# A change to a kernel

A Trainium2 kernel in raw Bass. Each change is traced through the code before it is run; then its result is given, and at the end why.

## The inputs

From the reference program:

~~~python
kernel_name = 'mk_macaron_d2_jaxref_r8_36fe85'
~~~

The reference program's inputs, by name, type and shape:

~~~text
L0_attn_x: float32 [8, 256, 128]
L0_attn_Wq: float32 [128, 128]
L0_attn_bq: float32 [128]
L0_attn_Wk: float32 [128, 128]
L0_attn_bk: float32 [128]
L0_attn_Wv: float32 [128, 128]
L0_attn_bv: float32 [128]
L0_attn_Wo: float32 [128, 128]
L0_attn_bo: float32 [128]
L0_attn_Wd: float32 [64, 64]
L0_attn_bd: float32 [64]
L0_attn_Wg: float32 [64, 128]
L0_attn_bg: float32 [64]
L0_attn_Wgp: float32 [128, 64]
L0_attn_bgp: float32 [128]
L0_ffn_gate_w: float32 [128, 8]
L0_ffn_dense_1_w: float32 [8, 512, 128]
L0_ffn_dense_1_b: float32 [8, 512]
L0_ffn_dense_2_w: float32 [8, 128, 256]
L0_ffn_dense_2_b: float32 [8, 128]
L1_attn_source_embedding: float32 [256, 128]
L1_attn_value_embedding: float32 [256, 128]
L1_attn_Wq: float32 [128, 1024]
L1_attn_bq: float32 [1024]
L1_attn_Wk: float32 [128, 1024]
L1_attn_bk: float32 [1024]
L1_attn_Wv: float32 [128, 1024]
L1_attn_bv: float32 [1024]
L1_attn_Wo: float32 [1024, 128]
L1_attn_bo: float32 [128]
L1_attn_ln_g: float32 [128]
L1_attn_ln_b: float32 [128]
L1_ffn_W1: float32 [8, 256, 128]
L1_ffn_b1: float32 [8, 256]
L1_ffn_W2: float32 [8, 128, 256]
L1_ffn_b2: float32 [8, 128]
L1_ffn_Wg: float32 [8, 128]
L1_ffn_bg: float32 [8]
~~~

## The kernel

This version passes the check below. Parts that the changes do not touch are left out, as marked.

~~~python
from contextlib import ExitStack
import numpy as np
import concourse.bass as bass
from concourse import mybir
P = 128
F32 = mybir.dt.float32
BF16 = mybir.dt.bfloat16
U32 = mybir.dt.uint32
ALU = mybir.AluOpType
ACT = mybir.ActivationFunctionType
B, S, D = 8, 256, 128
T = B * S
# ... lines 13 to 25 left out
GT = 3 * CT
BS = 256
NBLK = (2 * GT * P - E) // BS + E
CAP = GT * P
AREAS = E * CAP // BS + NBLK - 2 * GT * P // BS
AHEAD_T, AHEAD_F, SLOTS, XSLOTS = 3, 2, 8, 6
GY, YSLOTS = 8, 4
# ... lines 33 to 48 left out
def build(nc, packed, packed_b, x_in, out):
    ctx = ExitStack()
    with ctx:
# ... lines 52 to 57 left out
        def after(e, s, n):
            if n > 0:
                e.wait_ge(s, n)
# ... lines 61 to 90 left out
        yg = sb("yg", 2 * GY * D)
# ... lines 92 to 101 left out
        idf, eq, O = sb("idf", 2 * NT), sb("eq", 2 * NT * E), sb("O", GT * E, BF16)
# ... lines 103 to 105 left out
        pos, posk, posf = sb("pos", GT * E), sb("posk", 2 * GT * E), sb("posf", 2 * GT)
        posu = [sb(f"posu{n}", 2 * GT, U32) for n in range(2)]
        offs, posg = sb("offs", 4 * E), [sb(f"posg{n}", 2 * GT, U32) for n in range(2)]
        delta, bsum, gd = sb("delta", E), sb("bsum", NBLK), sb("gd", 2 * GT)
# ... lines 110 to 159 left out
        s_sc = sem("s_sc")
# ... lines 161 to 163 left out
        s_g = [sem(f"s_g{n}") for n in range(GY)]
# ... lines 165 to 796 left out
        def act_xn(e, m):
            e.wait_ge(R["rstd"], m.q + 1)
            after(e, s_sc, 16 * 2 * GT * m.scattered)
# ... lines 800 to 861 left out
        def act_block_store(e, g, n):
            b = g.first + n
            e.wait_ge(M["ye"], b + 1)
            if n == 0:
                after(e, M["x"], GT * g.i)
# ... lines 867 to 1191 left out
        def stats_steps(e, m):
# ... lines 1193 to 1198 left out
            elif m.stage == 2:
                e.wait_ge(M["x"], GT * S1.i + S1.order.index(m.c * CT + CT - 1) + 1)
# ... lines 1201 to 1295 left out
        def place_part_steps(e, m):
# ... lines 1297 to 1310 left out
            e.tensor_reduce(three(posf[:, :], GT)[:, :, to], posk[:, 0:2 * CT * E].rearrange("p (j t e) -> p j t e", j=2, e=E),
# ... lines 1312 to 1314 left out
            e.tensor_copy(three(posu[g.p][:, :], GT)[:, :, to], three(posf[:, :], GT)[:, :, to]).then_inc(M["posu"], 1)
# ... lines 1316 to 1318 left out
        def place_end_steps(e, g):
# ... lines 1320 to 1364 left out
            for j in range(2):
                i = e.tensor_tensor(three(posk[:, j * GT * E:(j + 1) * GT * E], E), three(eq[:, j * NT * E:j * NT * E + GT * E], E),
                                    rows_of(delta[:, :], GT, E), ALU.mult)
# ... lines 1368 to 1436 left out
        def combine_steps(e, g, ts):
            for t in ts:
                y, m = t % GY * 2 * D, g.order[t]
                e.wait_ge(s_g[t % GY], 32 * (g.i * (2 if t % GY < GT - GY else 1) + t // GY + 1))
                e.scalar_tensor_tensor(out=x[:, g.tile(m)], in0=yg[:, y:y + D], scalar=pw[g.p][:, m:m + 1],
                                       in1=x[:, g.tile(m)], op0=ALU.mult, op1=ALU.add).then_inc(M["xa"], 1)
            for t in ts:
                y, m = t % GY * 2 * D + D, g.order[t]
                yield
                e.wait_ge(M["xa"], GT * g.i + t + 1)
# ... lines 1447 to 1584 left out
        COMBINE_A0 = {5 + 2 * t: t for t in range(GT)}
# ... lines 1586 to 1626 left out
        def dve_a1_norm(e, c):
            if c == 0:
                e.wait_ge(F["x"], D2.x0 + E)
            else:
                e.wait_ge(M["x"], GT * S2.i + CT * c)
# ... lines 1632 to 1782 left out
            if j == 8:
                dve_stats(e, p1)
            elif j == 12:
                dve_choice(e, p1)
            elif j == 15:
                dve_stats(e, p2)
        def dve_beside_d2(e, j):
            p1, p2, p3 = S2.parts
            if j == 0:
                dve_stats(e, p3)
                dve_top2(e, D2.m)
            elif j == 2:
                dve_choice(e, D2.m)
            elif j == 3:
                dve_top2(e, p2)
                dve_comb(e, D2)
            elif j == 4:
                dve_choice(e, p2)
                dve_place_part(e, p2)
            elif j == 7:
                dve_top2(e, p3)
            elif j == 8:
                dve_choice(e, p3)
            elif j == 9:
                dve_place_part(e, p3)
                dve_place_end(e, S2)
            elif j == 12:
                dve_b2(e, D2)
        def dve_beside_s2(e, n):
            if 1 <= n < FB + 3:
                dve_a1_key(e, n - 1)
            if n == 1:
                dve_a1_norm(e, 0)
            elif n == NBLK - 8:
                dve_a1_xn(e, 0)
            elif n >= NBLK - 4 and n < NBLK - 1:
                dve_a1_step(e, n - NBLK)
        def dve_beside_s3(e, n):
            if n == 0:
                dve_a1_tail(e, NC - 1)
            elif n == 1:
                dve_a1_end(e, NC - 1)
            elif n == 2:
                dve_stats(e, D3.m)
            elif n == 8:
                dve_top2(e, D3.m)
            elif n == 10:
                dve_choice(e, D3.m)
                dve_comb(e, D3)
            elif n == 15:
                dve_b2(e, D3)
        COMBINE_D3 = {7: (0,), 9: (1,), 11: (2, 3), 13: (4,), 15: (5,), 17: (6, 7), 19: (8, 9, 10, 11)}
        def dve_beside_d3(e, j):
            if j in COMBINE_D3:
                for t in COMBINE_D3[j]:
                    dve_combine(e, S3, (t,))
        def vector_program(e):
            dve_setup(e)
            dve_stats(e, D0.m)
            dve_xn(e, D0.m)
            dve_stats(e, S0.parts[0])
            dve_dense(e, D0, dve_beside_d0)
            dve_blocks(e, S0, dve_beside_s0)
            dve_a0(e)
            dve_blocks(e, S1, dve_beside_s1)
            dve_dense(e, D1, dve_beside_d1)
            dve_dense(e, D2, dve_beside_d2)
            dve_blocks(e, S2, dve_beside_s2)
            ends = place_end_steps(e, S3)
            for p in range(-1, PAIRS):
                dve_a1_step(e, p, ends)
            for _ in ends:
                pass
            dve_blocks(e, S3, dve_beside_s3)
            dve_dense(e, D3, dve_beside_d3)
        def pool_rstd(e, m):
            r = rstdM[m.q % 4]
            e.wait_ge(R["mv"], m.q + 1)
            e.tensor_tensor(r[:, 0:CT], r[:, CT:], mhalf[:, :], ALU.pow).then_inc(R["veps"], 1)
            e.wait_ge(R["veps"], m.q + 1)
# ... lines 1863 to 1868 stand in the diff
            for i in range(lo, hi):
                t, k = i // 2, i % 2
                if g is S0 and t % CT == 0 and k == 0:
                    e.wait_ge(s_fill[t // CT], 16 if t // CT < 2 else 32)
# ... lines 1873 to 1878 stand in the diff
                e.wait_ge(M["posu"], g.posg_done())
                for n in range(YSLOTS):
                    e.wait_ge(s_ys[n], 16 * ((g.first + NBLK + YSLOTS - 1 - n) // YSLOTS))
            for i in range(lo, hi):
                t, k = i // 2, i % 2
                if k == 0:
                    after(e, M["x"], GT * g.i + max(t - GY + 1, 0))
# ... lines 1886 to 1891 stand in the diff
            e.tensor_scalar(rstd[:, CT:CT + 2], mv[:, 1:4:2], LN_EPS, None, ALU.add).then_inc(A["veps"], 1)
            e.wait_ge(A["veps"], b + 1)
            e.tensor_tensor(rstd[:, 0:2], rstd[:, CT:CT + 2], mhalf[:, 0:2], ALU.pow).then_inc(A["rstd"], 1)
            e.wait_ge(A["rstd"], b + 1)
            e.tensor_tensor(rstd[:, 2:4], mv[:, 0:4:2], rstd[:, 0:2], ALU.mult).then_inc(A["nmr"], 1)
            e.wait_ge(A["nmr"], 2 * b + 1)
            e.tensor_scalar(rstd[:, 2:4], rstd[:, 2:4], -1.0, None, ALU.mult).then_inc(A["nmr"], 1)
        def pool_a0_negm(e, a):
            m = m8s[:, a % 4 * 16 * ROUNDS:(a % 4 + 1) * 16 * ROUNDS].rearrange("p (n k) -> p n k", n=2)
            e.wait_ge(A["tk"], a * TK + 2)
            after(e, A["e"], a - 1)
            e.tensor_scalar(negm[:, a % 2 * 2:a % 2 * 2 + 2], m[:, :, 0], -DH0 ** -0.5, None, ALU.mult).then_inc(A["negm"], 1)
        def pool_a0(e):
            for a in range(8 * B):
                b, r = a // 8, a % 8
                if b > 0 and b + 1 < B and r == 0:
                    pool_a0_rstd(e, b + 1)
                if a in NORM_A0:
                    pool_rstd(e, S1.parts[NORM_A0[a]])
                pool_a0_negm(e, a)
                if a < 8 * B - 1:
                    any_select(e, a)
                if a == 0:
                    pool_a0_rstd(e, 1)
                elif a <= 2:
                    pool_gather(e, S0, 2 * a - 2, 2 * a)
                elif a <= 2 * GT - 2:
                    pool_gather(e, S0, a + 1, a + 2)
                if a in SCATTER_A0:
                    pool_scatter(e, S1, *SCATTER_A0[a])
        def pool_a1_rstd(e, c):
            e.wait_ge(C["mv"], c + 1)
            e.tensor_scalar(rstd[:, CT:2 * CT], mv[:, 1:2 * CT:2], LN_EPS, None, ALU.add).then_inc(C["veps"], 1)
            e.wait_ge(C["veps"], c + 1)
            e.tensor_tensor(rstd[:, 0:CT], rstd[:, CT:2 * CT], mhalf[:, 0:CT], ALU.pow).then_inc(C["rstd"], 1)
        def row(name):
            return cst(name, 0, D).unsqueeze(1).to_broadcast([P, CT, D])
        def rows4(a):
            return a.rearrange("p (q d) -> p q d", q=CT)
        def pool_a1_keep(e, c):
            e.wait_ge(C["xn"], c + 1)
            after(e, C["x"], c - 1)
            e.tensor_tensor(rows4(zacc[c % 2][:, :]), rows4(xn[:, :]), row("a1_bo"), ALU.add)
            to = rows4(x[:, chunk(ORDER[c])])
            e.tensor_tensor(to, to, row("a1_b"), ALU.add).then_inc(C["keep"], 1)
        def pool_a1_end(e, c):
            e.wait_ge(C["mv2"], c + 1)
            after(e, C["x"], c)
            e.tensor_scalar(rstd2[:, CT:2 * CT], mv2[:, 1:2 * CT:2], LN_EPS2, None, ALU.add).then_inc(C["end"], 1)
            e.wait_ge(C["end"], 3 * c + 1)
            e.tensor_tensor(rstd2[:, 0:CT], rstd2[:, CT:2 * CT], mhalf[:, 0:CT], ALU.pow).then_inc(C["end"], 1)
        def beat_d1(e, t):
            e.wait_ge(F["h"], D1.j0 + t + 1)
        def beat_first_pairs(e, t):
            after(e, C["PV"], 2 * t)
        def beat_d3(e, t):
            e.wait_ge(F["h"], D3.j0 + min(t + 2, 2 * E))
        def gpsimd_program(e):
            e.memset(qn[:, 0:ZEROS], 0.0).then_inc(s_zero, 1)
            e.wait_ge(s_mhalf, 1)
            for m in [D0.m] + S0.parts:
                pool_rstd(e, m)
            pool_scatter(e, S0)
            pool_a0_rstd(e, 0)
            pool_a0(e)
            pool_scatter(e, S1, SCATTERED_A0)
            pool_rstd(e, D1.m)
            pool_gather(e, S1, 0, 14, beat_d1)
            pool_rstd(e, S2.parts[0])
            pool_gather(e, S1, 14, beat=beat_d1)
            pool_rstd(e, D2.m)
            pool_scatter(e, S2, 0, 4)
            pool_rstd(e, S2.parts[1])
            pool_scatter(e, S2, 4, 7)
            pool_rstd(e, S2.parts[2])
            pool_scatter(e, S2, 7)
            pool_a1_rstd(e, 0)
            pool_a1_keep(e, 0)
            pool_gather(e, S2, 0, 2 * CT, beat_first_pairs)
            pool_a1_rstd(e, 1)
# ... lines 1972 to 2007 left out
        def sync_blocks(e, g):
            e.wait_ge(M["map"], 2 * g.i + 2)
            if g is S3:
                e.wait_ge(s_sc, 16 * 2 * GT * (g.i + 1))
            for n in range(NBLK):
# ... lines 2013 to 2017 left out
                if n == FIRST_X - 1:
                    first = [rows_at(e, g, k) for k in range(FIRST_X)]
                    e.wait_ge(s_sc, 16 * 2 * GT * (g.i + 1))
# ... lines 2021 to 2028 left out
        def _(e):
# ... lines 2030 to 2090 left out
            def store(t, n):
                e.wait_ge(M["x"], GT * S3.i + t + n)
# ... lines 2093 to 2188 left out
~~~

## The check

Each version is built for the chip and then run in the instruction-level simulator with its race detector on. The run must end, and the outputs must be finite and agree with the reference within bounds. A version can fail by a data race, a semaphore race, a deadlock, NaN or inf, wrong values, a read of memory that it has not written, or a refusal by the build. The simulator fills memory that was never written with NaN and refuses most reads of bytes that still belong to an earlier tile.

## Change 1, to the kernel above

~~~diff
--- before.py
+++ after.py
@@ -1863,6 +1863,14 @@
             e.tensor_tensor(r[:, CT:], mvM[m.q % 4][:, 0:2 * CT:2], r[:, 0:CT], ALU.mult).then_inc(R["rstd"], 1)
         def at(pos_, t, k):
             return bass.IndirectOffsetOnAxis(ap=pos_[:, k * GT + t:k * GT + t + 1], axis=0)
+        FLIGHT_S, FLIGHT_G = 2, 2
+        def scatters_landed(e, g, i):
+            after(e, s_sc, 16 * (2 * GT * g.i + i))
+        def gather_landed(e, g, i):
+            if i >= 0:
+                t, k = i // 2, i % 2
+                uses = g.i * (2 if t % GY < GT - GY else 1) + t // GY
+                e.wait_ge(s_g[t % GY], 16 * (2 * uses + k + 1))
         def pool_scatter(e, g, lo=0, hi=2 * GT, beat=None):
             if lo == 0:
                 after(e, M["bT"], NBLK * g.i)
@@ -1873,6 +1881,7 @@
                 e.wait_ge(M["posu"], g.parts[t // CT].nth_posu)
                 if beat and k == 0:
                     beat(e, t)
+                scatters_landed(e, g, i + 1 - FLIGHT_S)
                 e.indirect_dma_start(xsc[:, :], at(posu[g.p], t, k), xnS[:, g.tile(t)], None).then_inc(s_sc, 16)
         def pool_gather(e, g, lo=0, hi=2 * GT, beat=None):
             if lo == 0:
@@ -1886,6 +1895,7 @@
                     if beat:
                         beat(e, t)
                 y = (t % GY * 2 + k) * D
+                gather_landed(e, g, i - FLIGHT_G)
                 e.indirect_dma_start(yg[:, y:y + D], None, ys[:, :], at(posg[g.p], g.order[t], k)).then_inc(s_g[t % GY], 16)
         def pool_a0_rstd(e, b):
             e.wait_ge(A["mv"], b + 1)
~~~

### Trace

1. The hunks.
 - Hunk 1 adds `FLIGHT_S, FLIGHT_G = 2, 2`, `scatters_landed` (waits on `s_sc`) and `gather_landed` (waits on `s_g[t % GY]`).
 - Hunk 2 calls `scatters_landed(e, g, i + 1 - FLIGHT_S)` before each scatter from `xnS` to `xsc`.
 - Hunk 3 calls `gather_landed(e, g, i - FLIGHT_G)` before each gather from `ys` into `yg`.
 - No tensor, shape or DMA operand changes; only waits on the Pool queue are added.

2. Constants. `COMBINE_D3` covers tiles 0 to 11, and `GT = 3 * CT`, so GT = 12 and CT = 4. GY = 8 makes GT - GY = 4, and a group has 24 scatters and 24 gathers. `GT`, `GY`, `s_sc`, `s_g` and `after` are all bound above the new helpers.

3. Does the scatter wait ever ask for more than has been issued? Before scatter i of group g the value is 16 * (24 * g.i + i - 1), with 24 * g.i + i scatters issued.
 - S0, i = 0: n = -16, skipped by `if n > 0`.
 - S0, i = 1: n = 0, skipped.
 - S0, i = 2: n = 16, with two issued.
 - S0, i = 12: n = 176, with twelve issued.
 - S0, i = 23: n = 352, with 23 issued.
 - S1, i = 0: n = 368, with 24 issued.

 Every value is reachable from earlier instructions on the same queue, so these waits cannot hang.

4. Which increments can meet the scatter wait? At S0, i = 2, scatters 0 and 1 have both been issued by `.then_inc(s_sc, 16)`, and no wait between them orders their completions: the wait at i = 1 is skipped. The wait is for 16 out of a possible 32. The Trainium skill's DMA page says each of the 16 engines posts its own +1, and that when two DMAs in flight share one semaphore, a wait for an earlier one's count can pass on early increments of the later one. So 16 can come from scatter 0, from scatter 1, or from a mixture. The semaphore does not identify the scatter that landed.

5. Does a neighbouring wait close this? The printed lines ahead of the second and third scatter are `M["posu"]`, which is incremented by a vector copy, the optional `beat`, and for S0 `s_fill` at `t % CT == 0 and k == 0`. None waits for a scatter. S0 is called as `pool_scatter(e, S0)` without a beat. The ambiguity therefore remains, and it recurs at i = 3: wait 32 with scatters 0 to 2 issued, where passing at i = 2 proved neither 0 nor 1 complete.

6. How do the existing waits on `s_sc` differ? `act_xn` waits `16 * 2 * GT * m.scattered`, and `sync_blocks` waits `16 * 2 * GT * (g.i + 1)`. These are whole-group totals. A total of everything issued so far needs every increment, whereas the new values are one scatter short of the issued total.

7. Gather counts. For i = 2 the helper gets 0: t = 0, k = 0, uses = 0, value 16 on `s_g[0]`. For i = 3 it gets 1: value 32. For i = 18 it gets 16: t = 8, k = 0, uses = 1, value 48. For i = 23 it gets 21: t = 10, k = 1, uses = 1, `s_g[2]` at 64. These agree with `combine_steps`, whose 32 * (uses + 1) uses the same factor of 2 for slots 0 to 3. For g.i = 1, slot 0 starts at 64, matching two earlier uses. All are reachable.

8. Is the gather wait for k = 0 unambiguous? At i = 2, gathers 0 and 1 have both been issued on `s_g[0]`, one for each k. Value 16 can come from either, so the defect is the same. The k = 1 waits ask for the whole of what was issued on that slot and are sound. At i = 18 the value 48 on `s_g[0]` again faces two outstanding gathers, those of t = 8.

9. Could the ambiguous waits corrupt data? `combine_steps` still waits the full 32 multiples, and block readers still wait the group total. No data consumer depends on the partial counts; the new waits only throttle. Values should stay right, and no memory order is removed. The damage is confined to the semaphore ordering itself.

10. Weighing. The first fault met is the S0 scatter at i = 2, waiting for 16 on `s_sc` with two unordered scatters outstanding. It is present on every schedule, because the program text issues both before the wait. A race detector that follows increments should report it. The remaining doubt is whether the detector treats DMAs of one Pool queue as completing in order; the Trainium skill denies such an order. The forecast is a semaphore race.

Verdict before the run: it fails with a semaphore race (chance of passing: 21 in 100).

### Result

The version failed with a semaphore race.

~~~text
SemaphoreRace: Pool (I-2482) waits for semaphore $151 s_sc >= 16, which can be met by Pool (I-2474) (incremented it to 16) and also by Pool (I-2478) (incremented it to 32): on hardware the wait may pass after either.
~~~

## Trying a fix

Step 4 found it: I-2482 waits `s_sc` >= 16, while I-2474 (to 16) and I-2478 (to 32) are scatters 0 and 1. Step 8's gather waits share it. Each wait must count everything issued on its semaphore; waiting once per pair does so and keeps the limit of two.

~~~diff
--- before.py
+++ after.py
@@ -1882,5 +1882,6 @@
                 if beat and k == 0:
                     beat(e, t)
-                scatters_landed(e, g, i + 1 - FLIGHT_S)
+                if i % FLIGHT_S == 0:
+                    scatters_landed(e, g, i)
                 e.indirect_dma_start(xsc[:, :], at(posu[g.p], t, k), xnS[:, g.tile(t)], None).then_inc(s_sc, 16)
         def pool_gather(e, g, lo=0, hi=2 * GT, beat=None):
@@ -1896,5 +1897,6 @@
                         beat(e, t)
                 y = (t % GY * 2 + k) * D
-                gather_landed(e, g, i - FLIGHT_G)
+                if i % FLIGHT_G == 0:
+                    gather_landed(e, g, i - 1)
                 e.indirect_dma_start(yg[:, y:y + D], None, ys[:, :], at(posg[g.p], g.order[t], k)).then_inc(s_g[t % GY], 16)
         def pool_a0_rstd(e, b):
~~~

Before scatter 2 the wait becomes 32, the sum of both scatters issued; before each later even scatter it is again the full total, across groups too. Before gather 2 it is 32 on `s_g[0]`, and before gather 18 it is 64, both full slot totals. Every count comes from earlier DMAs on the Pool queue, so no deadlock is added. The main remaining risk is a left-out use of either semaphore that breaks these counts. Chance of passing: 91 in 100.

The patched version passed the check.

The run confirms that waits for the full issued total, taken once per pair, pass the check; it was not run on a chip. The patch cures the fault and keeps two in flight within a group. It gives up some overlap: an even scatter or gather now also waits for the one just before it, except gather 0 of a group, which gets no new wait. The try's sentence that each wait must count everything issued on its semaphore is stricter than the rule: an increment that a wait does not count is safe when it is ordered after the wait or after the increments that the wait counted. Nothing ordered scatter 1's increment in either way, so here the full total was the plain way out. The first message named only `s_sc`, so no run tested the gather hunk alone.

## Why change 1 failed

The deciding rule is the message's, and the Trainium skill's DMA page agrees: with two DMAs in flight on one semaphore, early increments of the later can fill the earlier's count. Before the change, the printed waits on `s_sc` asked for whole-group totals, which need every increment of the group.

On a chip the wait may pass too early, as the message says, but the printed readers of the scattered rows, such as `sync_blocks`, still wait for the group total. No printed data depends on the partial count, so harm to results is not shown; not run.

The trace in hindsight. The forecast was right, and for the reported cause. Step 4 decided it, with steps 3 and 5 supplying the counts and the missing order. Step 8's second fault, value 16 on `s_g[0]` at i = 2, is not named by the message, so it was not run to a report. The patched version lacks it: at i = 2 it waits for gather 1, value 32. The result settles step 10's doubt: the checker does not take two DMAs of the Pool queue as completing in order. Step 9's claim that values stay right was not run on the failing version.

To carry over. When a change adds a wait that throttles DMAs sharing one semaphore, compare the awaited value with all that has been issued on it; a wait that lags behind that total, with the DMAs unordered, can be met by the wrong one.
